# A change to a kernel

A Trainium2 kernel in raw Bass. Each change is traced through the code before it is run; then its result is given, and at the end why.

## The kernel

This version passes the check below. Parts that the changes do not touch are left out, as marked.

~~~python
from contextlib import ExitStack
import concourse.bass as bass
from concourse import mybir
F32 = mybir.dt.float32
F32R = mybir.dt.float32r
BF16 = mybir.dt.bfloat16
I32 = mybir.dt.int32
ALU = mybir.AluOpType
ACT = mybir.ActivationFunctionType
AX = mybir.AxisListType
RED = bass.bass_isa.ReduceOp
P = 128
# ... lines 13 to 15 left out
STRIPS = 4
# ... lines 17 to 19 left out
    N, F = x.shape
    TILES = N // P
    GROUPS = N // ROWS
    FK = F // P
# ... lines 24 to 34 left out
            ident=sb("ident", [P, P]), identb=sb("identb", [P, P], BF16),
# ... lines 36 to 48 left out
def project(nc, dims, x, w, keep, wh_rows, r_row, dsh_row):
    F, TILES, FK, FE = dims["F"], dims["TILES"], dims["FK"], dims["FE"]
    SLOTS = 2
    ident, identb, s_all, d_all = keep["ident"], keep["identb"], keep["s"], keep["d"]
    q_all, f_all, ext, flag, whsum = keep["q"], keep["f"], keep["ext"], keep["flag"], keep["whsum"]
    with ExitStack() as ctx:
# ... lines 55 to 64 left out
        wh = sb("wh", [P, SLOTS, FE])
# ... lines 66 to 69 left out
        bias = sb("bias", [P, 2])
# ... lines 71 to 75 left out
        ps_w = ctx.enter_context(nc.psum_tensor("ps_w", [P, SLOTS, 512], F32))
# ... lines 77 to 106 left out
                def store(i, k):
                    sp.wait_ge(wh_ready, i * SLOTS + k + 1 + SLOTS)
                    sp.dma_start(wh_rows[bass.ds((i * SLOTS + k) * P, P), :], wh[:, k, :]).then_inc(wh_stored[k], 16)
# ... lines 110 to 219 left out
def attend(nc, dims, adj, keep, wh_rows, att_rows, r_row, dsh_row):
    F, TILES, GROUPS, FE, NCH = (dims[k] for k in ("F", "TILES", "GROUPS", "FE", "NCH"))
# ... lines 222 to 226 left out
    identb, ident = keep["identb"], keep["ident"]
    q_all, f_all, flag = keep["q"], keep["f"], keep["flag"]
    with ExitStack() as ctx:
        def sb(name, shape, dt=F32):
            return ctx.enter_context(nc.sbuf_tensor(name, shape, dt))
# ... lines 232 to 244 left out
        acc = ctx.enter_context(nc.psum_tensor("acc", [P, STRIPS, 512], F32))
        turned = ctx.enter_context(nc.psum_tensor("turned", [P, CHUNK, 1024], BF16))
# ... lines 247 to 265 left out
        with nc.Block() as block:
# ... lines 267 to 309 left out
            def _(pe):
                def turn(n, m, k):
                    if k == 0:
                        pe.wait_ge(mask_ready, n + 1)
                    pe.wait_ge(q_made, n * CHUNK + k + 1)
                    for s in range(STRIPS):
                        last = nc.tensor.transpose(turned[:, k, s * P:(s + 1) * P], mask[:, m, s, k * P:(k + 1) * P], identb[:, :])
                    last.then_inc(turn_done, 1)
                def products(n, c, g, k, first=False, final=False):
# ... lines 319 to 330 left out
                    for s in range(STRIPS):
                        cols = slice(s * P, (s + 1) * P)
                        last = nc.tensor.matmul(acc[:, s, 0:FE], q_lo[:, k, cols], g_hi[:, bass.ds(j, 1), :].rearrange("p a f -> p (a f)"),
# ... lines 334 to 385 left out
            def _(act):
# ... lines 387 to 400 left out
                def body(base, g_out=None):
                    for k in range(BODY):
                        high_part(base + k, k)
                        if g_out is not None and k == 3:
                            evacuate(g_out)
# ... lines 406 to 422 left out
def split_parts(nc, dims, keep, wh_rows, g_hi, g_lo, adj_sb):
    TILES, FE = dims["TILES"], dims["FE"]
    f_all = keep["f"]
    SLOTS, PER = 2, 4
    with ExitStack() as ctx:
# ... lines 428 to 438 left out
        with nc.Block() as block:
# ... lines 440 to 448 left out
            def _(act):
                with act.Fori(0, STEPS) as i:
                    for k in range(SLOTS):
                        act.wait_ge(rows_in[k], i * 16 + 16)
                        for t in range(PER):
                            tile = i * (SLOTS * PER) + (k * PER + t)
                            nc.scalar.activation(g_hi[:, bass.ds(tile, 1), :].rearrange("p a f -> p (a f)"), slot(k)[:, t, :], ACT.Copy,
                                                 scale=f_all[:, bass.ds(tile, 1)]).then_inc(hi_made, 1)
# ... lines 457 to 468 left out
def slow_path(nc, dims, adj, keep, wh_rows, att_rows, dsh_row, sem, sb, buf, acc, turned):
    F, TILES, FE = dims["F"], dims["TILES"], dims["FE"]
    W = CHUNK * P
    C = dims["N"] // W
    ident, s_all, ext = keep["ident"], keep["s"], keep["ext"]
# ... lines 474 to 479 left out
    mx = sb("sl_mx", [P, C])
    row = sb("sl_row", [P, 6])
    in1, in2, stored = sem("sl_in1"), sem("sl_in2"), sem("sl_stored")
# ... lines 483 to 486 left out
    turn, wt_done, prod = sem("sl_turn"), sem("sl_wt_done"), sem("sl_prod")
# ... lines 488 to 517 left out
    def tensor(pe):
        with pe.Fori(0, TILES) as t:
            with pe.Fori(0, C) as c:
                n = t * C + c
                pe.wait_ge(pick2, n + 1)
                for k in range(CHUNK):
                    last = nc.tensor.transpose(ps_t[:, k * P:(k + 1) * P], picked[:, k * P:(k + 1) * P], ident[:, :])
                last.then_inc(turn, 1)
                pe.wait_ge(wt_done, n + 1)
                for k in range(CHUNK):
                    last = nc.tensor.matmul(acc[:, 0, 0:FE], wt[:, k * P:(k + 1) * P], whc[:, k, :],
# ... lines 529 to 535 left out
    def vector(dve):
# ... lines 537 to 539 left out
        with dve.Fori(0, TILES) as t:
            with dve.Fori(0, C) as c:
                dve.wait_ge(in1, (t * C + c) * 32 + 32)
                neighbours(dsh, pick1, t * C + c + 1)
                nc.vector.tensor_reduce(mx[:, bass.ds(c, 1)], picked, AX.X, ALU.max).then_inc(max_done, 1)
            def step(i, ins):
                ins.then_inc(row_step, 1)
                dve.wait_ge(row_step, t * 6 + (i + 7))
# ... lines 548 to 555 left out
            dve.wait_ge(stored, t * 16 + 16)
            nc.vector.memset(total, 0.0).then_inc(zeroed, 1)
            with dve.Fori(0, C) as c:
                n = t * C + c
                dve.wait_ge(in2, n * 48 + 48)
                nc.vector.tensor_scalar(z, dsh, row[:, 0:1], row[:, 3:4], ALU.add, ALU.min).then_inc(z_done, 1)
                dve.wait_ge(z_done, n + 1)
                nc.vector.scalar_tensor_tensor(out=lz, in0=z, scalar=SLOPE, in1=z, op0=ALU.mult, op1=ALU.max).then_inc(lz_done, 1)
                dve.wait_ge(ex_done, n + 1)
                neighbours(ex, pick2, n + 1)
                dve.wait_ge(turn, n + 1)
# ... lines 567 to 570 left out
                nc.vector.tensor_tensor(total, total, acc[:, 0, 0:FE], ALU.add).then_inc(add_done, 1)
    return dict(sync=sync, pool=pool, tensor=tensor, scalar=scalar, vector=vector)
def fuse(nc, dims, x, w, keep, wh_rows, att_rows, out):
    F, TILES, GROUPS, FE, FK, N = (dims[k] for k in ("F", "TILES", "GROUPS", "FE", "FK", "N"))
    S = w["abp_w"].shape[0]
    DI = w["fe1_w"].shape[1]
    G1 = w["g1_w"].shape[1]
    ident, whsum = keep["ident"], keep["whsum"]
# ... lines 579 to 588 left out
    with ExitStack() as ctx:
        def sb(name, shape, dt=F32):
            return ctx.enter_context(nc.sbuf_tensor(name, shape, dt))
# ... lines 592 to 595 left out
        vec = {n: sb(n + "_bc", [P, w[n].shape[0]]) for n in spread}
        cpw = sb("cpw_bc", [P, S])
        cpb1 = sb("cpb1", [P, 1])
        d2 = sb("d2", [P, 1])
        half = sb("minus_half", [P, 1])
        prepare(nc, w, mats, bias_of, bias_at, NB, LO_ROW, hi, lo, brow, ones, vec, cpw, cpb1, d2, half)
        def rows(name, width, dt=F32):
            return sb(name, [P, STRIPS, width], dt)
        wh, xr, num = rows("wh_in", FE), rows("x_in", F), rows("att_in", FE)
        wht_hi, wht_lo = rows("wht_hi", F, F32R), rows("wht_lo", F, F32R)
        vt_hi, vt_lo = rows("vt_hi", DI, F32R), rows("vt_lo", DI, F32R)
        abt_hi, abt_lo = rows("abt_hi", S, F32R), rows("abt_lo", S, F32R)
        v, th = rows("v", DI), rows("th", DI)
        ab, e = rows("ab", S), rows("e", S)
        hs0 = rows("hs0", F)
        ha, hs, he, fused = rows("ha", F), rows("hs", F), rows("he", F), rows("fused", F)
        tg = rows("tg", F)
        cj = rows("cj", S)
        st = {n: rows("st_" + n, 6) for n in ("fe", "g", "f", "o")}
        mv = {n: rows("mv_" + n, 2) for n in ("fe", "g", "f", "o")}
        ve = {n: rows("ve_" + n, 3) for n in ("fe", "g", "f", "o")}
        sc = rows("sc", 8)
        ps = ctx.enter_context(nc.psum_tensor("ps", [P, 8, 512], F32))
        steps = ["in_wh", "in_x", "in_att",
# ... lines 620 to 623 left out
                 "t_g", "hi_g", "lo_g", "g2", "tg", "dl", "hh", "m", "f", "f_st", "f_mv", "f_ve", "f_rs", "f_nm", "f_xh", "f_g", "f_n", "y",
                 "o_st", "o_mv", "o_ve", "o_rs", "o_nm", "o_out", "settled", "stored"]
        dma_steps = ("in_wh", "in_x", "in_att", "stored")
        sems = {n: ctx.enter_context(nc.semaphore("fu_" + n)) for n in steps if n not in dma_steps}
        for n in dma_steps:
            for s in range(STRIPS):
                sems[n, s] = ctx.enter_context(nc.semaphore(f"fu_{n}{s}"))
        class Strip:
            def __init__(self, eng, g, s):
                self.eng, self.g, self.s = eng, g, s
            def need(self, *names):
                for n in names:
                    if n in dma_steps:
                        self.eng.wait_ge(sems[n, self.s], self.g * 16 + 32)
                    else:
                        self.eng.wait_ge(sems[n], self.g * STRIPS + (self.s + 1 + STRIPS))
            def free(self, *names):
                for n in names:
                    if n in dma_steps:
                        self.eng.wait_ge(sems[n, self.s], self.g * 16 + 16)
                    else:
                        self.eng.wait_ge(sems[n], self.g * STRIPS + (self.s + 1))
            def settle(self):
                self.eng.sem_inc(sems["settled"], 1)
            def done(self, name, ins):
                if name in dma_steps:
                    ins.then_inc(sems[name, self.s], 16)
                else:
                    ins.then_inc(sems[name], 1)
        with nc.Block() as block:
            @block.sync
            def _(sp):
                for n in steps:
                    if n in dma_steps:
                        for s in range(STRIPS):
                            sp.sem_inc(sems[n, s], 16)
                    else:
                        sp.sem_inc(sems[n], STRIPS)
        xg = x.rearrange("(g s p) f -> g s p f", s=STRIPS, p=P)
        whg = wh_rows.rearrange("(g s p) f -> g s p f", s=STRIPS, p=P)
        attg = att_rows.rearrange("(g s p) f -> g s p f", s=STRIPS, p=P)
        outg = out.rearrange("(g s p) f -> g s p f", s=STRIPS, p=P)
        with nc.Block() as block:
            @block.sync
            def _(sp):
                with sp.Fori(0, GROUPS) as g:
                    for s in range(STRIPS):
                        k = Strip(sp, g, s)
                        k.free("hs0", "t_wh")
                        k.done("in_wh", sp.dma_start(wh[:, s, :], whg[bass.ds(g, 1), s].rearrange("g p f -> (g p) f")))
                    for s in range(STRIPS):
                        k = Strip(sp, g, s)
                        k.free("hn", "wr")
                        k.done("in_att", sp.dma_start(num[:, s, :], attg[bass.ds(g, 1), s].rearrange("g p f -> (g p) f")))
                    for s in range(STRIPS):
# ... lines 679 to 698 stand in the diff
                        nc.tensor.matmul(o, a_hi, hi[mat][:, i, c0:c1], start=False, stop=False)
# ... lines 700 to 819 stand in the diff
            def _(pool):
                def inverse_std(k, n):
                    k.need(n + "_mv")
                    k.settle()
                    k.done(n + "_ve", nc.gpsimd.tensor_scalar(ve[n][:, k.s, 0:1], mv[n][:, k.s, 1:2], EPS, None, ALU.add))
                    k.need(n + "_ve")
                    k.done(n + "_rs", nc.gpsimd.tensor_tensor(ve[n][:, k.s, 1:2], ve[n][:, k.s, 0:1], half[:, :], ALU.pow))
                    k.need(n + "_rs")
# ... lines 828 to 954 stand in the diff
    with ExitStack() as ctx:
        def sb(name, shape, dt=F32):
            return ctx.enter_context(nc.sbuf_tensor(name, shape, dt))
        def sem(name):
            return ctx.enter_context(nc.semaphore(name))
        raw = sb("raw", [P, SLOTS, WIDE])
        braw = sb("braw", [LO_ROW + 1, NB])
        bhi = sb("bhi", [LO_ROW + 1, NB], F32R)
        small = sb("small", [P, 2])
        araw = sb("araw", [LO_ROW + 1, cpw.shape[1]])
        raw_in = [sem(f"wp_raw_in{k}") for k in range(SLOTS)]
        vec_in = sem("wp_vec_in")
        bias_in = sem("wp_bias_in")
        cleared = sem("wp_cleared")
        hi_made = sem("wp_hi_made")
        lo_made = sem("wp_lo_made")
        bias_hi = sem("wp_bias_hi")
        summed = sem("wp_summed")
        done = sem("wp_done")
        S = cpw.shape[1]
        DT = bias_at["W_bcdt"] + 2 * S
        n_vec = len(vec) + 3
        n_bias = 2 * len(mats) + 2
        with nc.Block() as block:
            @block.sync
            def _(sp):
                for i, (n, (m, k, c)) in enumerate(mats.items()):
                    if i >= SLOTS:
                        sp.wait_ge(lo_made, i - SLOTS + 1)
                    sp.dma_start(raw[:, i % SLOTS, 0:k * c].rearrange("p (k c) -> p k c", k=k),
                                 m.rearrange("(k p) c -> p k c", p=P)).then_inc(raw_in[i % SLOTS], 16)
            @block.scalar
            def _(act):
# ... lines 988 to 994 left out
                for n, t in vec.items():
                    act.dma_start(t[:, :], w[n].partition_broadcast(P)).then_inc(vec_in, 16)
                act.dma_start(cpw[:, :], w["cp_w"].rearrange("s o -> (s o)").partition_broadcast(P)).then_inc(vec_in, 16)
                act.dma_start(small[:, 0:1], w["cp_b"].partition_broadcast(P)).then_inc(vec_in, 16)
                act.dma_start(small[:, 1:2], w["D"].partition_broadcast(P)).then_inc(vec_in, 16)
                for i, (n, (m, k, c)) in enumerate(mats.items()):
                    act.wait_ge(raw_in[i % SLOTS], 16 * (i // SLOTS + 1))
                    nc.scalar.copy(hi[n][:, :, :].rearrange("p k c -> p (k c)"), raw[:, i % SLOTS, 0:k * c]).then_inc(hi_made, 1)
                act.wait_ge(summed, 2)
                act.wait_ge(cleared, 1)
                nc.scalar.copy(brow[0:1, :], braw[0:1, :]).then_inc(bias_hi, 1)
                nc.scalar.copy(bhi[LO_ROW:LO_ROW + 1, :], braw[LO_ROW:LO_ROW + 1, :]).then_inc(bias_hi, 1)
# ... lines 1007 to 1011 left out
            def _(dve):
                nc.vector.memset(ones[:, :].bitcast(F32), 1.0).then_inc(done, 1)
                for i, (n, (m, k, c)) in enumerate(mats.items()):
                    dve.wait_ge(hi_made, i + 1)
                    nc.vector.tensor_tensor(lo[n][:, :, :].rearrange("p k c -> p (k c)"), raw[:, i % SLOTS, 0:k * c],
                                            hi[n][:, :, :].rearrange("p k c -> p (k c)").bitcast(F32), ALU.subtract).then_inc(lo_made, 1)
                dve.wait_ge(bias_in, 16 * n_bias)
                for r in (0, LO_ROW):
                    nc.vector.tensor_tensor(braw[r:r + 1, DT:DT + S], braw[r:r + 1, DT:DT + S], araw[r:r + 1, :], ALU.add).then_inc(summed, 1)
                dve.wait_ge(vec_in, 16 * n_vec)
                nc.vector.tensor_scalar(cpb1[:, :], small[:, 0:1], 1.0, None, ALU.add).then_inc(done, 1)
                nc.vector.tensor_scalar(d2[:, :], small[:, 1:2], 2.0, None, ALU.mult).then_inc(done, 1)
                dve.wait_ge(bias_hi, 2)
                nc.vector.tensor_tensor(brow[LO_ROW:LO_ROW + 1, :], braw[LO_ROW:LO_ROW + 1, :], bhi[LO_ROW:LO_ROW + 1, :].bitcast(F32),
                                        ALU.subtract).then_inc(done, 1)
# ... lines 1027 to 1044 left out
~~~

## The check

Each version is built for the chip and then run in the instruction-level simulator with its race detector on. The run must end, and the outputs must be finite and agree with the reference within bounds. A version can fail by a data race, a semaphore race, a deadlock, NaN or inf, wrong values, a read of memory that it has not written, or a refusal by the build. The simulator fills memory that was never written with NaN and refuses most reads of bytes that still belong to an earlier tile.

## Change 1, to the kernel above

~~~diff
--- before.py
+++ after.py
@@ -679,20 +679,22 @@
                         k = Strip(sp, g, s)
                         k.free("y")
                         k.done("in_x", sp.dma_start(xr[:, s, :], xg[bass.ds(g, 1), s].rearrange("g p f -> (g p) f")))
+            half_of = dict(t_wh=0, fe1=1, bc=0, t_fe=1, fe2=0, t_ab=1, abp=0, t_hs0=1, hz_h=0, hz_z=1, t_u=0, out=1,
+                           t_co=0, g1=1, t_g=0, g2=1)
+            def bank(name, k):
+                return ps[:, half_of[name] * STRIPS + k.s, :]
+            def blocks(t, k, n):
+                return [t[:, k.s, i * P:(i + 1) * P] for i in range(n)]
             @block.tensor
             def _(pe):
-                place = {n: i for i, n in enumerate(
-                    ("t_wh", "fe1", "bc", "t_ab", "abp", "t_fe", "fe2", "t_hs0", "hz_h", "hz_z", "t_u", "out", "t_co", "g1", "t_g", "g2"))}
-                def bank(name, s):
-                    return ps[:, place[name] % 2 * STRIPS + s, :]
-                def turn(k, name, blocks):
-                    for i, b in enumerate(blocks):
-                        last = nc.tensor.transpose(bank(name, k.s)[:, i * P:(i + 1) * P], b, ident[:, :])
+                def turn(k, name, parts):
+                    for i, b in enumerate(parts):
+                        last = nc.tensor.transpose(bank(name, k)[:, i * P:(i + 1) * P], b, ident[:, :])
                     k.done(name, last)
                 def product(k, name, mat, left_hi, left_lo, c0=0, c1=None):
                     _, nk, nc_ = mats[mat]
                     c1 = nc_ if c1 is None else c1
-                    o = bank(name, k.s)[:, 0:c1 - c0]
+                    o = bank(name, k)[:, 0:c1 - c0]
                     nc.tensor.matmul(o, ones[:, :], brow[:, bias_at[mat] + c0:bias_at[mat] + c1], start=True, stop=False)
                     for i in range(nk):
                         a_hi, a_lo = left_hi[:, k.s, i * P:(i + 1) * P], left_lo[:, k.s, i * P:(i + 1) * P]
@@ -700,120 +702,143 @@
                         nc.tensor.matmul(o, a_hi, lo[mat][:, i, c0:c1], start=False, stop=False)
                         last = nc.tensor.matmul(o, a_lo, hi[mat][:, i, c0:c1], start=False, stop=i == nk - 1)
                     k.done(name, last)
+                def t_wh(k):
+                    k.need("in_wh")
+                    k.free("lo_g")
+                    turn(k, "t_wh", blocks(wh, k, FK))
+                def fe1(k):
+                    k.need("lo_wh")
+                    k.free("tg")
+                    product(k, "fe1", "fe1_w", wht_hi, wht_lo)
+                def bc(k):
+                    product(k, "bc", "W_bcdt", wht_hi, wht_lo)
+                def t_fe(k):
+                    k.need("fe_v")
+                    turn(k, "t_fe", blocks(v, k, DI // P))
+                def fe2(k):
+                    k.need("lo_fe", "ab")
+                    product(k, "fe2", "fe2_w", vt_hi, vt_lo)
+                def t_ab(k):
+                    turn(k, "t_ab", [ab[:, k.s, :]])
+                def abp(k):
+                    k.need("lo_ab", "he")
+                    product(k, "abp", "abp_w", abt_hi, abt_lo)
+                def t_hs0(k):
+                    k.need("hs0")
+                    turn(k, "t_hs0", blocks(hs0, k, FK))
+                def hz(k):
+                    k.need("lo_hs0")
+                    product(k, "hz_h", "W_hz", wht_hi, wht_lo, 0, DI)
+                    product(k, "hz_z", "W_hz", wht_hi, wht_lo, DI, 2 * DI)
+                def t_u(k):
+                    k.need("u")
+                    turn(k, "t_u", blocks(v, k, DI // P))
+                def out_(k):
+                    k.need("lo_u")
+                    product(k, "out", "out_w", vt_hi, vt_lo)
+                def t_co(k):
+                    k.need("hs", "ha")
+                    turn(k, "t_co", blocks(ha, k, FK) + blocks(hs, k, FK))
+                def g1(k):
+                    k.need("lo_co")
+                    product(k, "g1", "g1_w", vt_hi, vt_lo)
+                def t_g(k):
+                    k.need("g_v")
+                    turn(k, "t_g", blocks(v, k, G1 // P))
+                def g2(k):
+                    k.need("lo_g")
+                    product(k, "g2", "g2_w", vt_hi, vt_lo)
                 with pe.Fori(0, GROUPS) as g:
-                    strips = [Strip(pe, g, s) for s in range(STRIPS)]
-                    for k in strips:
-                        k.need("in_wh")
-                        k.free("lo_g")
-                        turn(k, "t_wh", [wh[:, k.s, i * P:(i + 1) * P] for i in range(FK)])
-                    for k in strips:
-                        k.need("lo_wh")
-                        k.free("tg")
-                        product(k, "fe1", "fe1_w", wht_hi, wht_lo)
-                    for k in strips:
-                        product(k, "bc", "W_bcdt", wht_hi, wht_lo)
-                    for k in strips:
-                        k.need("ab", "fe_xh")
-                        turn(k, "t_ab", [ab[:, k.s, :]])
-                    for k in strips:
-                        k.need("lo_ab")
-                        product(k, "abp", "abp_w", abt_hi, abt_lo)
-                    for k in strips:
-                        k.need("fe_v")
-                        turn(k, "t_fe", [v[:, k.s, i * P:(i + 1) * P] for i in range(DI // P)])
-                    for k in strips:
-                        k.need("lo_fe", "hs0")
-                        product(k, "fe2", "fe2_w", vt_hi, vt_lo)
-                    for k in strips:
-                        turn(k, "t_hs0", [hs0[:, k.s, i * P:(i + 1) * P] for i in range(FK)])
-                    for k in strips:
-                        k.need("lo_hs0", "he")
-                        product(k, "hz_h", "W_hz", wht_hi, wht_lo, 0, DI)
-                    for k in strips:
-                        product(k, "hz_z", "W_hz", wht_hi, wht_lo, DI, 2 * DI)
-                    for k in strips:
-                        k.need("u")
-                        turn(k, "t_u", [v[:, k.s, i * P:(i + 1) * P] for i in range(DI // P)])
-                    for k in strips:
-                        k.need("lo_u")
-                        product(k, "out", "out_w", vt_hi, vt_lo)
-                    for k in strips:
-                        k.need("hs", "ha")
-                        turn(k, "t_co", [t[:, k.s, i * P:(i + 1) * P] for t in (ha, hs) for i in range(FK)])
-                    for k in strips:
-                        k.need("lo_co")
-                        product(k, "g1", "g1_w", vt_hi, vt_lo)
-                    for k in strips:
-                        k.need("g_v")
-                        turn(k, "t_g", [v[:, k.s, i * P:(i + 1) * P] for i in range(G1 // P)])
-                    for k in strips:
-                        k.need("lo_g")
-                        product(k, "g2", "g2_w", vt_hi, vt_lo)
-            def bank_of(i, s):
-                return ps[:, i % 2 * STRIPS + s, :]
+                    a, b, c, d = (Strip(pe, g, s) for s in range(STRIPS))
+                    t_wh(a), t_wh(b), fe1(a), t_wh(c), fe1(b), t_wh(d), fe1(c), fe1(d)
+                    bc(a), bc(b), bc(c), t_fe(a), bc(d), t_fe(b)
+                    fe2(a), t_ab(a), t_fe(c), fe2(b), t_ab(b), t_fe(d), abp(a), fe2(c), t_ab(c), abp(b)
+                    t_hs0(a), fe2(d), t_ab(d), abp(c), t_hs0(b)
+                    hz(a), abp(d), t_hs0(c), hz(b), t_hs0(d), hz(c), t_u(a), hz(d), t_u(b)
+                    out_(a), t_u(c), out_(b), t_u(d), out_(c), t_co(a), out_(d), t_co(b)
+                    g1(a), t_co(c), g1(b), t_co(d), g1(c), t_g(a), g1(d)
+                    g2(a), t_g(b), g2(b), t_g(c), g2(c), t_g(d), g2(d)
             @block.scalar
             def _(act):
-                def high(k, name, src_step, dst, src, width, scale=1.0):
-                    k.need(src_step)
-                    k.done(name, nc.scalar.activation(dst[:, k.s, 0:width], src[:, 0:width], ACT.Copy, scale=scale))
-                with act.Fori(0, GROUPS) as g:
-                    strips = [Strip(act, g, s) for s in range(STRIPS)]
-                    for k in strips:
-                        k.free("hz_z")
-                        high(k, "hi_wh", "t_wh", wht_hi, bank_of(0, k.s), F)
-                    for k in strips:
-                        k.need("fe_nm")
-                        k.done("fe_xh", nc.scalar.activation(v[:, k.s, :], bank_of(1, k.s), ACT.Identity,
-                                                             scale=ve["fe"][:, k.s, 1:2], bias=ve["fe"][:, k.s, 2:3]))
-                    for k in strips:
-                        k.need("mx")
-                        k.done("e", nc.scalar.activation(e[:, k.s, :], bank_of(2, k.s)[:, 2 * S:3 * S], ACT.Exp,
-                                                         bias=sc[:, k.s, 0:1], accum_out=sc[:, k.s, 1:2]))
-                    for k in strips:
-                        high(k, "hi_ab", "t_ab", abt_hi, bank_of(3, k.s), S)
-                    for k in strips:
-                        k.need("fe_n")
-                        k.done("fe_th", nc.scalar.activation(th[:, k.s, :], v[:, k.s, :], ACT.Tanh, scale=0.5))
-                    for k in strips:
-                        high(k, "hi_fe", "t_fe", vt_hi, bank_of(5, k.s), DI, 0.5)
-                    for k in strips:
-                        high(k, "hi_hs0", "t_hs0", wht_hi, bank_of(7, k.s), F)
-                    for k in strips:
-                        k.need("fe2")
-                        k.done("he", nc.scalar.copy(he[:, k.s, :], bank_of(6, k.s)[:, 0:F]))
-                    for k in strips:
-                        k.need("hz_z", "fe_v")
-                        k.done("z_th", nc.scalar.activation(th[:, k.s, :], bank_of(9, k.s), ACT.Tanh, scale=0.5))
-                    for k in strips:
-                        k.need("fe2")
-                        high(k, "hi_u", "t_u", vt_hi, bank_of(10, k.s), DI, 0.5)
-                    for k in strips:
-                        k.need("out", "c1")
-                        k.done("hs", nc.scalar.activation(hs[:, k.s, :], bank_of(11, k.s)[:, 0:F], ACT.Copy, scale=sc[:, k.s, 4:5]))
-                    for k in strips:
-                        high(k, "hi_co", "t_co", vt_hi, bank_of(12, k.s), G1)
-                    for k in strips:
-                        k.need("g_nm")
-                        k.done("g_xh", nc.scalar.activation(v[:, k.s, :], bank_of(13, k.s), ACT.Identity,
-                                                            scale=ve["g"][:, k.s, 1:2], bias=ve["g"][:, k.s, 2:3]))
-                    for k in strips:
-                        k.need("g_n")
-                        k.done("g_th", nc.scalar.activation(th[:, k.s, :], v[:, k.s, :], ACT.Tanh, scale=0.5))
-                    for k in strips:
-                        high(k, "hi_g", "t_g", vt_hi, bank_of(14, k.s), G1, 0.5)
-                    for k in strips:
-                        k.need("g2")
-                        k.done("tg", nc.scalar.activation(tg[:, k.s, :], bank_of(15, k.s)[:, 0:F], ACT.Tanh, scale=0.5))
-                    for k in strips:
-                        k.need("f_nm")
-                        k.done("f_xh", nc.scalar.activation(fused[:, k.s, :], fused[:, k.s, :], ACT.Identity,
-                                                            scale=ve["f"][:, k.s, 1:2], bias=ve["f"][:, k.s, 2:3]))
-                    for k in strips:
-                        k.need("o_nm")
-                        k.done("o_out", nc.scalar.activation(fused[:, k.s, :], fused[:, k.s, :], ACT.Identity,
-                                                             scale=ve["o"][:, k.s, 1:2], bias=ve["o"][:, k.s, 2:3]))
-                        k.need("o_out")
-                        k.done("stored", act.dma_start(outg[bass.ds(g, 1), k.s].rearrange("g p f -> (g p) f"), fused[:, k.s, :]))
+                def high(k, name, dst, width, scale=1.0):
+                    k.need("t_" + name)
+                    k.done("hi_" + name, nc.scalar.activation(dst[:, k.s, 0:width], bank("t_" + name, k)[:, 0:width], ACT.Copy, scale=scale))
+                def normal(k, n, dst, src):
+                    k.need(n + "_nm")
+                    k.done({"fe": "fe_xh", "g": "g_xh", "f": "f_xh", "o": "o_out"}[n],
+                           nc.scalar.activation(dst, src, ACT.Identity, scale=ve[n][:, k.s, 1:2], bias=ve[n][:, k.s, 2:3]))
+                def hi_wh(k):
+                    k.free("hz_z")
+                    high(k, "wh", wht_hi, F)
+                def fe_xh(k):
+                    k.free("t_g")
+                    normal(k, "fe", v[:, k.s, :], bank("fe1", k))
+                def e_(k):
+                    k.need("mx")
+                    k.done("e", nc.scalar.activation(e[:, k.s, :], bank("bc", k)[:, 2 * S:3 * S], ACT.Exp,
+                                                     bias=sc[:, k.s, 0:1], accum_out=sc[:, k.s, 1:2]))
+                def fe_th(k):
+                    k.need("fe_n")
+                    k.done("fe_th", nc.scalar.activation(th[:, k.s, :], v[:, k.s, :], ACT.Tanh, scale=0.5))
+                def hi_fe(k):
+                    k.free("g2")
+                    high(k, "fe", vt_hi, DI, 0.5)
+                def hi_ab(k):
+                    high(k, "ab", abt_hi, S)
+                def he_(k):
+                    k.need("fe2")
+                    k.free("f")
+                    k.done("he", nc.scalar.copy(he[:, k.s, :], bank("fe2", k)[:, 0:F]))
+                def hi_hs0(k):
+                    high(k, "hs0", wht_hi, F)
+                def z_th(k):
+                    k.need("hz_z", "fe_v")
+                    k.done("z_th", nc.scalar.activation(th[:, k.s, :], bank("hz_z", k), ACT.Tanh, scale=0.5))
+                def hi_u(k):
+                    high(k, "u", vt_hi, DI, 0.5)
+                def hs_(k):
+                    k.need("out", "c1")
+                    k.done("hs", nc.scalar.activation(hs[:, k.s, :], bank("out", k)[:, 0:F], ACT.Copy, scale=sc[:, k.s, 4:5]))
+                def hi_co(k):
+                    high(k, "co", vt_hi, G1)
+                def g_xh(k):
+                    normal(k, "g", v[:, k.s, :], bank("g1", k))
+                def g_th(k):
+                    k.need("g_n")
+                    k.done("g_th", nc.scalar.activation(th[:, k.s, :], v[:, k.s, :], ACT.Tanh, scale=0.5))
+                def hi_g(k):
+                    high(k, "g", vt_hi, G1, 0.5)
+                def tg_(k):
+                    k.need("g2")
+                    k.free("m")
+                    k.done("tg", nc.scalar.activation(tg[:, k.s, :], bank("g2", k)[:, 0:F], ACT.Tanh, scale=0.5))
+                def f_xh(k):
+                    normal(k, "f", fused[:, k.s, :], fused[:, k.s, :])
+                def store(k):
+                    normal(k, "o", fused[:, k.s, :], fused[:, k.s, :])
+                    k.need("o_out")
+                    k.done("stored", act.dma_start(outg[bass.ds(k.g, 1), k.s].rearrange("g p f -> (g p) f"), fused[:, k.s, :]))
+                def body(g, tail):
+                    a, b, c, d = (Strip(act, g, s) for s in range(STRIPS))
+                    prev = [Strip(act, g - 1, s) for s in range(STRIPS)]
+                    def last(step, i):
+                        if tail:
+                            step(prev[i])
+                    hi_wh(a), hi_wh(b), hi_wh(c), hi_wh(d)
+                    fe_xh(a), fe_xh(b), fe_xh(c), fe_th(a), fe_xh(d)
+                    e_(a), fe_th(b), e_(b), last(f_xh, 0), fe_th(c), e_(c), hi_fe(a), fe_th(d), e_(d), last(f_xh, 1)
+                    hi_fe(b), he_(a), hi_ab(a), hi_fe(c), he_(b), hi_ab(b), hi_fe(d), he_(c), hi_ab(c), hi_hs0(a)
+                    he_(d), hi_ab(d), hi_hs0(b), last(f_xh, 2), z_th(a), hi_hs0(c), last(f_xh, 3), z_th(b), hi_hs0(d), z_th(c), hi_u(a), z_th(d), hi_u(b)
+                    hs_(a), hi_u(c), last(store, 0), hs_(b), hi_u(d), last(store, 1), hs_(c), hi_co(a), last(store, 2), hs_(d), hi_co(b), last(store, 3)
+                    hi_co(c), g_xh(a), hi_co(d), g_th(a), g_xh(b), g_th(b), g_xh(c), hi_g(a), g_th(c), g_xh(d)
+                    hi_g(b), tg_(a), g_th(d), hi_g(c), tg_(b), hi_g(d), tg_(c), tg_(d)
+                body(0, False)
+                with act.Fori(1, GROUPS) as g:
+                    body(g, True)
+                for s in range(STRIPS):
+                    f_xh(Strip(act, GROUPS - 1, s))
+                for s in range(STRIPS):
+                    store(Strip(act, GROUPS - 1, s))
                 for s in range(STRIPS):
                     act.wait_ge(sems["stored", s], 16 * (GROUPS + 1))
             @block.gpsimd
@@ -828,127 +853,182 @@
                     k.settle()
                     k.done(n + "_nm", nc.gpsimd.tensor_scalar(ve[n][:, k.s, 2:3], mv[n][:, k.s, 0:1], ve[n][:, k.s, 1:2], -1.0,
                                                               ALU.mult, ALU.mult))
-                with pool.Fori(0, GROUPS) as g:
-                    strips = [Strip(pool, g, s) for s in range(STRIPS)]
-                    for k in strips:
-                        inverse_std(k, "fe")
-                    for k in strips:
-                        inverse_std(k, "g")
-                    for k in strips:
-                        k.need("hs", "ha", "he")
-                        k.done("dl", nc.gpsimd.tensor_tensor(ha[:, k.s, :], ha[:, k.s, :], hs[:, k.s, :], ALU.subtract))
-                        k.done("hh", nc.gpsimd.tensor_tensor(he[:, k.s, :], he[:, k.s, :], hs[:, k.s, :], ALU.add))
-                    for k in strips:
+                def fe_n(k):
+                    k.need("fe_g")
+                    k.done("fe_n", nc.gpsimd.tensor_tensor(v[:, k.s, :], v[:, k.s, :], vec["fe_ln_b"][:, :], ALU.add))
+                def f_n(k):
+                    k.need("f_g")
+                    k.done("f_n", nc.gpsimd.tensor_tensor(fused[:, k.s, :], fused[:, k.s, :], vec["ln_b"][:, :], ALU.add))
+                def y(k):
+                    k.need("f_n", "in_x")
+                    k.done("y", nc.gpsimd.tensor_tensor(fused[:, k.s, :], fused[:, k.s, :], xr[:, k.s, :], ALU.add))
+                def differences(k):
+                    k.need("hs", "ha", "he", "t_co")
+                    k.done("dl", nc.gpsimd.tensor_tensor(ha[:, k.s, :], ha[:, k.s, :], hs[:, k.s, :], ALU.subtract))
+                    k.done("hh", nc.gpsimd.tensor_tensor(he[:, k.s, :], he[:, k.s, :], hs[:, k.s, :], ALU.add))
+                def body(g, tail):
+                    a, b, c, d = (Strip(pool, g, s) for s in range(STRIPS))
+                    prev = [Strip(pool, g - 1, s) for s in range(STRIPS)] if tail else []
+                    inverse_std(a, "fe"), inverse_std(b, "fe"), fe_n(a), inverse_std(c, "fe"), fe_n(b), inverse_std(d, "fe"), fe_n(c), fe_n(d)
+                    for k in prev:
                         inverse_std(k, "f")
-                    for k in strips:
+                    for k in prev:
+                        f_n(k), y(k)
+                    for k in prev:
                         inverse_std(k, "o")
+                    differences(a), differences(b)
+                    inverse_std(a, "g"), differences(c), inverse_std(b, "g"), differences(d), inverse_std(c, "g"), inverse_std(d, "g")
+                body(0, False)
+                with pool.Fori(1, GROUPS) as g:
+                    body(g, True)
+                prev = [Strip(pool, GROUPS - 1, s) for s in range(STRIPS)]
+                for k in prev:
+                    inverse_std(k, "f")
+                for k in prev:
+                    f_n(k), y(k)
+                for k in prev:
+                    inverse_std(k, "o")
             @block.vector
             def _(dve):
-                def low(k, name, hi_step, dst, src, hi_t, width, scale=1.0):
-                    k.need(hi_step)
-                    k.done(name, nc.vector.scalar_tensor_tensor(out=dst[:, k.s, 0:width], in0=src[:, 0:width], scalar=scale,
-                                                                in1=hi_t[:, k.s, 0:width].bitcast(F32), op0=ALU.mult, op1=ALU.subtract))
-                def moments(strips, n, src):
-                    for k in strips:
-                        k.need({"fe": "fe1", "g": "g1", "f": "f", "o": "y"}[n])
-                        k.done(n + "_st", nc.vector.bn_stats(st[n][:, k.s, :], src(k)))
-                    for k in strips:
-                        k.need(n + "_st")
-                        k.settle()
-                        k.done(n + "_mv", nc.vector.bn_aggr(mv[n][:, k.s, :], st[n][:, k.s, :]))
-                def scale_shift(strips, n, t, gain, shift):
-                    for k in strips:
-                        k.need(n + "_xh")
-                        k.done(n + "_g", nc.vector.tensor_tensor(t[:, k.s, :], t[:, k.s, :], vec[gain][:, :], ALU.mult))
-                    for k in strips:
-                        k.need(n + "_g")
-                        k.done(n + "_n", nc.vector.tensor_tensor(t[:, k.s, :], t[:, k.s, :], vec[shift][:, :], ALU.add))
-                def twice_silu(strips, n):
-                    for k in strips:
-                        k.need(n + "_th")
-                        k.done(n + "_v", nc.vector.scalar_tensor_tensor(out=v[:, k.s, :], in0=th[:, k.s, :], scalar=1.0, in1=v[:, k.s, :],
-                                                                        op0=ALU.add, op1=ALU.mult))
-                with dve.Fori(0, GROUPS) as g:
-                    strips = [Strip(dve, g, s) for s in range(STRIPS)]
-                    for k in strips:
-                        low(k, "lo_wh", "hi_wh", wht_lo, bank_of(0, k.s), wht_hi, F)
-                    moments(strips, "fe", lambda k: bank_of(1, k.s))
-                    for k in strips:
-                        k.need("bc")
-                        k.done("mx", nc.vector.tensor_reduce(sc[:, k.s, 0:1], bank_of(2, k.s)[:, 2 * S:3 * S], AX.X, ALU.max, negate=True))
-                    scale_shift(strips, "fe", v, "fe_ln_g", "fe_ln_b")
-                    for k in strips:
-                        k.need("e")
-                        k.done("es", nc.vector.reciprocal(sc[:, k.s, 2:3], sc[:, k.s, 1:2]))
-                    for k in strips:
-                        k.free("cd")
-                        k.done("cd", nc.vector.scalar_tensor_tensor(out=cj[:, k.s, :], in0=bank_of(2, k.s)[:, S:2 * S], scalar=1.0, in1=cpw[:, :],
-                                                                    op0=ALU.mult, op1=ALU.mult, accum_out=sc[:, k.s, 3:4]))
-                    for k in strips:
-                        k.need("es")
-                        k.done("ab", nc.vector.scalar_tensor_tensor(out=ab[:, k.s, :], in0=e[:, k.s, :], scalar=sc[:, k.s, 2:3],
-                                                                    in1=bank_of(2, k.s)[:, 0:S], op0=ALU.mult, op1=ALU.mult))
-                    for k in strips:
-                        k.need("cd")
-                        k.done("c1", nc.vector.tensor_tensor(sc[:, k.s, 4:5], sc[:, k.s, 3:4], cpb1[:, :], ALU.add))
-                    for k in strips:
-                        low(k, "lo_ab", "hi_ab", abt_lo, bank_of(3, k.s), abt_hi, S)
-                    twice_silu(strips, "fe")
-                    for k in strips:
-                        k.need("abp")
-                        k.done("hs0", nc.vector.tensor_tensor(hs0[:, k.s, :], bank_of(4, k.s)[:, 0:F], wh[:, k.s, 0:F], ALU.mult))
-                    for k in strips:
-                        low(k, "lo_fe", "hi_fe", vt_lo, bank_of(5, k.s), vt_hi, DI, 0.5)
-                    for k in strips:
-                        low(k, "lo_hs0", "hi_hs0", wht_lo, bank_of(7, k.s), wht_hi, F)
-                    for k in strips:
+                def low(k, name, dst, hi_t, width, scale=1.0):
+                    k.need("hi_" + name)
+                    k.done("lo_" + name, nc.vector.scalar_tensor_tensor(
+                        out=dst[:, k.s, 0:width], in0=bank("t_" + name, k)[:, 0:width], scalar=scale,
+                        in1=hi_t[:, k.s, 0:width].bitcast(F32), op0=ALU.mult, op1=ALU.subtract))
+                def moments(k, n, made, src):
+                    k.need(made)
+                    k.done(n + "_st", nc.vector.bn_stats(st[n][:, k.s, :], src))
+                def mean_var(k, n):
+                    k.need(n + "_st")
+                    k.settle()
+                    k.done(n + "_mv", nc.vector.bn_aggr(mv[n][:, k.s, :], st[n][:, k.s, :]))
+                def gain(k, n, t, by):
+                    k.need(n + "_xh")
+                    k.done(n + "_g", nc.vector.tensor_tensor(t[:, k.s, :], t[:, k.s, :], vec[by][:, :], ALU.mult))
+                def twice_silu(k, n):
+                    k.need(n + "_th")
+                    k.done(n + "_v", nc.vector.scalar_tensor_tensor(out=v[:, k.s, :], in0=th[:, k.s, :], scalar=1.0, in1=v[:, k.s, :],
+                                                                    op0=ALU.add, op1=ALU.mult))
+                def lo_wh(k):
+                    low(k, "wh", wht_lo, wht_hi, F)
+                def fe_st(k):
+                    moments(k, "fe", "fe1", bank("fe1", k))
+                def fe_mv(k):
+                    mean_var(k, "fe")
+                def fe_g(k):
+                    gain(k, "fe", v, "fe_ln_g")
+                def mx(k):
+                    k.need("bc")
+                    k.done("mx", nc.vector.tensor_reduce(sc[:, k.s, 0:1], bank("bc", k)[:, 2 * S:3 * S], AX.X, ALU.max, negate=True))
+                def c_dot(k):
+                    k.need("e")
+                    k.free("cd")
+                    k.done("cd", nc.vector.scalar_tensor_tensor(out=cj[:, k.s, :], in0=bank("bc", k)[:, S:2 * S], scalar=1.0, in1=cpw[:, :],
+                                                                op0=ALU.mult, op1=ALU.mult, accum_out=sc[:, k.s, 3:4]))
+                def ab_(k):
+                    k.done("es", nc.vector.reciprocal(sc[:, k.s, 2:3], sc[:, k.s, 1:2]))
+                    k.need("es")
+                    k.done("ab", nc.vector.scalar_tensor_tensor(out=ab[:, k.s, :], in0=e[:, k.s, :], scalar=sc[:, k.s, 2:3],
+                                                                in1=bank("bc", k)[:, 0:S], op0=ALU.mult, op1=ALU.mult))
+                def c1(k):
+                    k.need("cd")
+                    k.done("c1", nc.vector.tensor_tensor(sc[:, k.s, 4:5], sc[:, k.s, 3:4], cpb1[:, :], ALU.add))
+                def fe_v(k):
+                    twice_silu(k, "fe")
+                def lo_fe(k):
+                    low(k, "fe", vt_lo, vt_hi, DI, 0.5)
+                def lo_ab(k):
+                    low(k, "ab", abt_lo, abt_hi, S)
+                def hs0_(k):
+                    k.need("abp")
+                    k.done("hs0", nc.vector.tensor_tensor(hs0[:, k.s, :], bank("abp", k)[:, 0:F], wh[:, k.s, 0:F], ALU.mult))
+                def lo_hs0(k):
+                    low(k, "hs0", wht_lo, wht_hi, F)
+                def attention(ks):
+                    for k in ks:
                         k.need("in_att")
                         k.done("nn", nc.vector.tensor_scalar(sc[:, k.s, 5:6], num[:, k.s, F:F + 1], 0.0, None, ALU.is_equal))
-                    for k in strips:
+                    for k in ks:
                         k.need("nn")
                         k.done("ws", nc.vector.scalar_tensor_tensor(out=sc[:, k.s, 6:7], in0=sc[:, k.s, 5:6], scalar=float(N),
                                                                     in1=num[:, k.s, F:F + 1], op0=ALU.mult, op1=ALU.add))
-                    for k in strips:
+                    for k in ks:
                         k.need("ws")
                         k.done("wr", nc.vector.reciprocal(sc[:, k.s, 7:8], sc[:, k.s, 6:7]))
-                    for k in strips:
+                    for k in ks:
                         k.done("hn", nc.vector.scalar_tensor_tensor(out=ha[:, k.s, :], in0=whsum[:, :], scalar=sc[:, k.s, 5:6],
                                                                     in1=num[:, k.s, 0:F], op0=ALU.mult, op1=ALU.add))
-                    for k in strips:
+                    for k in ks:
                         k.need("wr", "hn")
                         k.done("ha", nc.vector.tensor_scalar(ha[:, k.s, :], ha[:, k.s, :], sc[:, k.s, 7:8], None, ALU.mult))
-                    for k in strips:
-                        k.need("z_th")
-                        k.done("w", nc.vector.scalar_tensor_tensor(out=v[:, k.s, :], in0=th[:, k.s, :], scalar=1.0, in1=bank_of(9, k.s),
-                                                                   op0=ALU.add, op1=ALU.mult))
-                    for k in strips:
-                        k.need("w")
-                        k.done("u", nc.vector.scalar_tensor_tensor(out=v[:, k.s, :], in0=v[:, k.s, :], scalar=d2[:, :], in1=bank_of(8, k.s),
-                                                                   op0=ALU.add, op1=ALU.mult))
-                    for k in strips:
-                        low(k, "lo_u", "hi_u", vt_lo, bank_of(10, k.s), vt_hi, DI, 0.5)
-                    for k in strips:
-                        low(k, "lo_co", "hi_co", vt_lo, bank_of(12, k.s), vt_hi, G1)
-                    moments(strips, "g", lambda k: bank_of(13, k.s))
-                    scale_shift(strips, "g", v, "g_ln_g", "g_ln_b")
-                    twice_silu(strips, "g")
-                    for k in strips:
-                        low(k, "lo_g", "hi_g", vt_lo, bank_of(14, k.s), vt_hi, G1, 0.5)
-                    for k in strips:
-                        k.need("tg", "dl")
-                        k.done("m", nc.vector.scalar_tensor_tensor(out=tg[:, k.s, :], in0=tg[:, k.s, :], scalar=1.0, in1=ha[:, k.s, :],
-                                                                   op0=ALU.add, op1=ALU.mult))
-                    for k in strips:
-                        k.need("m", "hh")
-                        k.free("stored")
-                        k.done("f", nc.vector.scalar_tensor_tensor(out=fused[:, k.s, :], in0=tg[:, k.s, :], scalar=0.5, in1=he[:, k.s, :],
-                                                                   op0=ALU.mult, op1=ALU.add))
-                    moments(strips, "f", lambda k: fused[:, k.s, :])
-                    scale_shift(strips, "f", fused, "ln_g", "ln_b")
-                    for k in strips:
-                        k.need("f_n", "in_x")
-                        k.done("y", nc.vector.tensor_tensor(fused[:, k.s, :], fused[:, k.s, :], xr[:, k.s, :], ALU.add))
-                    moments(strips, "o", lambda k: fused[:, k.s, :])
+                def u_(k):
+                    k.need("z_th")
+                    k.done("w", nc.vector.scalar_tensor_tensor(out=v[:, k.s, :], in0=th[:, k.s, :], scalar=1.0, in1=bank("hz_z", k),
+                                                               op0=ALU.add, op1=ALU.mult))
+                    k.need("w")
+                    k.done("u", nc.vector.scalar_tensor_tensor(out=v[:, k.s, :], in0=v[:, k.s, :], scalar=d2[:, :], in1=bank("hz_h", k),
+                                                               op0=ALU.add, op1=ALU.mult))
+                def lo_u(k):
+                    low(k, "u", vt_lo, vt_hi, DI, 0.5)
+                def lo_co(k):
+                    low(k, "co", vt_lo, vt_hi, G1)
+                def g_st(k):
+                    moments(k, "g", "g1", bank("g1", k))
+                def g_mv(k):
+                    mean_var(k, "g")
+                def g_gn(k):
+                    gain(k, "g", v, "g_ln_g")
+                    k.need("g_g")
+                    k.done("g_n", nc.vector.tensor_tensor(v[:, k.s, :], v[:, k.s, :], vec["g_ln_b"][:, :], ALU.add))
+                def g_v(k):
+                    twice_silu(k, "g")
+                def lo_g(k):
+                    low(k, "g", vt_lo, vt_hi, G1, 0.5)
+                def m(k):
+                    k.need("tg", "dl")
+                    k.done("m", nc.vector.scalar_tensor_tensor(out=tg[:, k.s, :], in0=tg[:, k.s, :], scalar=1.0, in1=ha[:, k.s, :],
+                                                               op0=ALU.add, op1=ALU.mult))
+                def f(k):
+                    k.need("m", "hh")
+                    k.free("stored")
+                    k.done("f", nc.vector.scalar_tensor_tensor(out=fused[:, k.s, :], in0=tg[:, k.s, :], scalar=0.5, in1=he[:, k.s, :],
+                                                               op0=ALU.mult, op1=ALU.add))
+                def f_st(k):
+                    moments(k, "f", "f", fused[:, k.s, :])
+                def f_mv(k):
+                    mean_var(k, "f")
+                def f_g(k):
+                    gain(k, "f", fused, "ln_g")
+                def o_st(k):
+                    moments(k, "o", "y", fused[:, k.s, :])
+                def o_mv(k):
+                    mean_var(k, "o")
+                def body(g, tail):
+                    a, b, c, d = (Strip(dve, g, s) for s in range(STRIPS))
+                    prev = [Strip(dve, g - 1, s) for s in range(STRIPS)]
+                    def last(step, *of):
+                        for i in of if tail else ():
+                            step(prev[i])
+                    lo_wh(a), lo_wh(b), last(m, 0), lo_wh(c), last(m, 1), lo_wh(d)
+                    fe_st(a), fe_mv(a), last(m, 2), fe_st(b), fe_mv(b), fe_g(a), fe_st(c), fe_mv(c), fe_g(b), last(m, 3)
+                    fe_st(d), fe_mv(d), fe_g(c), mx(a), last(f, 0), fe_g(d), mx(b), last(f, 1), last(f_st, 0), c_dot(a), ab_(a)
+                    mx(c), fe_v(a), last(f, 2), last(f_st, 1), last(f_mv, 0, 1), c_dot(b), ab_(b), fe_v(b), mx(d), lo_fe(a)
+                    c_dot(c), ab_(c), fe_v(c), lo_fe(b), lo_ab(a), c_dot(d), ab_(d), fe_v(d), lo_fe(c), lo_ab(b), hs0_(a), lo_fe(d)
+                    lo_ab(c), hs0_(b), lo_hs0(a), lo_ab(d), hs0_(c), lo_hs0(b), hs0_(d), lo_hs0(c), lo_hs0(d)
+                    last(f, 3), last(f_st, 2, 3), last(f_mv, 2, 3)
+                    c1(a), c1(b), c1(c), c1(d)
+                    last(f_g, 0, 1), u_(a), last(f_g, 2, 3), u_(b), lo_u(a), attention([a, b]), u_(c), lo_u(b), u_(d)
+                    lo_u(c), attention([c, d]), lo_u(d), last(o_st, 0), last(o_mv, 0), lo_co(a), last(o_st, 1), last(o_mv, 1), lo_co(b), lo_co(c)
+                    last(o_st, 2), last(o_mv, 2), g_st(a), g_mv(a), lo_co(d), last(o_st, 3), last(o_mv, 3)
+                    g_gn(a), g_st(b), g_mv(b), g_v(a), g_gn(b), g_st(c), g_mv(c), g_v(b), lo_g(a), g_gn(c), g_st(d), g_mv(d), g_v(c), lo_g(b), g_gn(d)
+                    g_v(d), lo_g(c), lo_g(d)
+                body(0, False)
+                with dve.Fori(1, GROUPS) as g:
+                    body(g, True)
+                prev = [Strip(dve, GROUPS - 1, s) for s in range(STRIPS)]
+                for step in (m, f, f_st, f_mv, f_g, o_st, o_mv):
+                    for k in prev:
+                        step(k)
 def prepare(nc, w, mats, bias_of, bias_at, NB, LO_ROW, hi, lo, brow, ones, vec, cpw, cpb1, d2, half):
     WIDE = max(k * c for _, k, c in mats.values())
     SLOTS = 2
~~~

### Trace

1. The diff, hunk by hunk.
- `half_of`, `bank` and `blocks` become shared. Each step maps to PSUM half 0 (banks 0 to 3) or half 1 (banks 4 to 7), plus the strip. The order t_fe, fe2, t_ab, abp replaces t_ab, abp, t_fe, fe2.
- Tensor queue: loops over strips become a hand-interleaved order over a, b, c, d. The waits are moved into step functions.
- Scalar queue: the same treatment. Group g-1's `f_xh` and `store` move into body g. New waits include `k.free("f")` in `he_`, `k.free("m")` in `tg_`, `k.free("t_g")` and `k.free("g2")`.
- Pool queue: takes over `fe_n`, `f_n` and `y`. The f and o statistics of g-1 run in body g.
- Vector queue: interleaved order. m, f, f_st, f_mv, f_g, o_st and o_mv of g-1 run in body g, with an epilogue after the loop.

2. Does any PSUM bank get overwritten under a reader? Per strip, the tensor order alternates halves: t_wh 0, fe1 1, bc 0, t_fe 1, fe2 0, t_ab 1, abp 0, t_hs0 1, hz_h 0, hz_z 1, t_u 0, out 1, t_co 0, g1 1, t_g 0, g2 1.
- t_wh over t_g: `k.free("lo_g")`. fe1 over g2: `k.free("tg")`.
- bc over t_wh: fe1 already needed lo_wh. t_fe over fe1: fe_v follows fe_xh, which follows fe_st.
- fe2 over bc: `k.need("lo_fe", "ab")`. The cd read sits ahead of es and ab on the vector queue, which the Trainium skill's PSUM page calls strict FIFO, and ab waits for es.
- t_ab over t_fe: fe2 needed lo_fe. abp over fe2: `k.need("lo_ab", "he")`. t_hs0 over t_ab: abp needed lo_ab.
- hz_h over abp: hs0 was needed by t_hs0. hz_z over t_hs0: lo_hs0. t_u over hz_h and out over hz_z: u follows w, which follows z_th.
- t_co over t_u: out needed lo_u. g1 over out: hs. t_g over t_co: lo_co. g2 over g1: g_v.
All banks are covered.

3. Can the scalar and vector engines read one bank at the same time? The bc bank goes mx, then e (`k.need("mx")`), then cd (`k.need("e")`). On hz_z, w needs z_th. On each transposed bank, lo needs hi. These pairs are ordered.

4. Are shared counters still filled in strip order? A step's semaphore is raised by one engine, in order a, b, c, d; for example he is raised at he_(a), he_(b), he_(c), he_(d). fe_n, f_n and y are now raised by pool only. `settled` is raised from two engines, but no printed line waits on it.

5. SBUF reuse within a strip:
- v: fe_xh frees t_g, w comes after z_th (needs hz_z and fe_v), and g_xh comes after the g chain.
- vt_hi: hi_fe frees g2; hi_u follows t_u, which follows fe2 on the tensor queue, whose matmuls complete in program order.
- wht_hi: hi_wh frees hz_z; hi_hs0 follows t_hs0, after fe1 and bc.
- ha: `differences` needs t_co before overwriting, and f(g-1), which waits for m(g-1), precedes `attention` of g on the vector queue.
- tg and he: `k.free("f")` in `he_`, which stands ahead of `tg_` on the scalar queue. fused: `k.free("stored")` in f, with the g-1 strip.
No unordered overwrite appears.

6. First trip, `body(0, False)`. The counters start at 4 from the `sem_inc(sems[n], STRIPS)` block. With g = 0, he_ on strip s waits f >= s + 1 and is satisfied by the initial 4. tg_ waits m >= s + 1, also satisfied. The tail calls are skipped. The vector order lo_ab(d), hs0_(c), lo_hs0(b), hs0_(d) is fed by the scalar order he_(d), hi_ab(d), and nothing blocks. This body can run through to lo_g(d).

7. Trip g = 1, with the tail on. Does each new `free` have its producer early enough on the vector queue? The counter f stands at 4, since body 0 issued no f.
- he_(a) waits f >= 1*4 + 1 = 5. `last(f, 0)` stands right after mx(a), before c_dot(a). It precedes everything that depends on he_(a).
- he_(b) waits f >= 6. `last(f, 1)` follows mx(b). It is early enough.
- he_(c) waits f >= 7. `last(f, 2)` follows fe_v(a). It is early enough.
- he_(d) waits f >= 8. That increment comes from `last(f, 3)`, in the line `last(f, 3), last(f_st, 2, 3), last(f_mv, 2, 3)`. This line stands after `lo_ab(c), hs0_(b), lo_hs0(a), lo_ab(d), hs0_(c), lo_hs0(b), hs0_(d), lo_hs0(c), lo_hs0(d)`.

8. Can the vector queue reach `last(f, 3)` without he_(d)? On the scalar queue the line is `he_(d), hi_ab(d), hi_hs0(b), ...`. The vector `lo_ab(d)` does `k.need("hi_" + name)`, that is hi_ab >= 1*4 + 3 + 1 + 4 = 12. The twelfth increment belongs to hi_ab(d), queued behind he_(d). The scalar sequence stops at he_(d)'s wait, so hi_ab stays at 11. The vector queue therefore stops at lo_ab(d), with f = 7.
A second path closes the same loop: hs0_(d) needs abp(d), and abp has `k.need("lo_ab", "he")`.
The cycle is scalar he_(d), waiting for vector f of strip d in group 0, which is queued behind vector lo_ab(d), waiting for scalar hi_ab(d), queued behind he_(d). No other engine raises f.

9. Could another increment lift f to 8? The start gives 4, and strips 0 to 2 of group 0 give 7. The only other calls are in the epilogue after the loop. None helps.

10. Does g = 1 exist? The definition of `ROWS` is not printed, but the view `"(g s p) f -> g s p f"` with s = 4 and p = 128 makes 512 rows per group. `split_parts` covers `SLOTS * PER` = 8 tiles per trip, so at least 1024 rows, hence at least two groups. N itself is left out. With a single group step 7 would not occur.

11. Remaining places. The m tail: `last(m, 3)` comes before fe_st(d) and needs only dl and tg of group 0. `tg_(d)` of g frees m(g-1, d), issued far earlier. Stores need o_nm, and y frees in_x; these show no cycle. Pool operands (ve, mv, half, v, fused, xr, vec, ha, he, hs) are all SBUF, so pool never touches PSUM. Names such as `blocks`, `bank` and `normal` are defined before use.

12. Weighing. Banks, counters and buffers hold through body 0. At g = 1, the wait `k.free("f")` in he_(d) depends on an f queued behind lo_ab(d), which depends on the instruction after that wait. The cycle is independent of timing, so the forecast is a deadlock; the only reservation is the unprinted group count.

Verdict before the run: it deadlocks (chance of passing: 5 in 100).

### Result

The version deadlocked.

~~~text
DeadlockException: Deadlock detected!
simulate(): machine quiescent with 14 timeline(s) still parked — deadlock:
  Core 0: ACT waits for DVE, DVE waits for ACT.
  The program has branches, so an instruction said to be still to come may never run.
  Core 0: ACT is stuck at I-3656 (TensorCopy, kernel.py:791): fu_f (Sem239) is 7 and must be >= 8. DVE I-4530 (TensorScalarPtr, kernel.py:994) adds 1 on each pass of its loop, and DVE is stuck in that loop at I-4618; 7 more instructions would add to it.
~~~

## Trying a fix

Step 8: ACT I-3656 is `he_(d)`, with `fu_f` at 7, needing 8; DVE I-4618 is likely `lo_ab(d)`. Step 11 misses the same slip: `f_xh` of strips 2 and 3, and every `store`, need statistics queued behind dependants. A repair must put the statistics first.

~~~diff
--- before.py
+++ after.py
@@ -1015,10 +1015,10 @@
                     mx(c), fe_v(a), last(f, 2), last(f_st, 1), last(f_mv, 0, 1), c_dot(b), ab_(b), fe_v(b), mx(d), lo_fe(a)
                     c_dot(c), ab_(c), fe_v(c), lo_fe(b), lo_ab(a), c_dot(d), ab_(d), fe_v(d), lo_fe(c), lo_ab(b), hs0_(a), lo_fe(d)
+                    last(f, 3), last(f_st, 2, 3), last(f_mv, 2, 3)
                     lo_ab(c), hs0_(b), lo_hs0(a), lo_ab(d), hs0_(c), lo_hs0(b), hs0_(d), lo_hs0(c), lo_hs0(d)
-                    last(f, 3), last(f_st, 2, 3), last(f_mv, 2, 3)
                     c1(a), c1(b), c1(c), c1(d)
                     last(f_g, 0, 1), u_(a), last(f_g, 2, 3), u_(b), lo_u(a), attention([a, b]), u_(c), lo_u(b), u_(d)
-                    lo_u(c), attention([c, d]), lo_u(d), last(o_st, 0), last(o_mv, 0), lo_co(a), last(o_st, 1), last(o_mv, 1), lo_co(b), lo_co(c)
-                    last(o_st, 2), last(o_mv, 2), g_st(a), g_mv(a), lo_co(d), last(o_st, 3), last(o_mv, 3)
+                    lo_u(c), attention([c, d]), last(o_st, 0, 1, 2, 3), last(o_mv, 0, 1, 2, 3), lo_u(d), lo_co(a), lo_co(b), lo_co(c)
+                    g_st(a), g_mv(a), lo_co(d)
                     g_gn(a), g_st(b), g_mv(b), g_v(a), g_gn(b), g_st(c), g_mv(c), g_v(b), lo_g(a), g_gn(c), g_st(d), g_mv(d), g_v(c), lo_g(b), g_gn(d)
                     g_v(d), lo_g(c), lo_g(d)
~~~

`last(f, 3)` now precedes `lo_ab(d)`, and `f_mv` of strips 2 and 3 precedes `lo_hs0(c)`, so `he_(d)` and both `f_xh` calls can proceed. All `o_mv` calls precede `lo_u(d)`; their `y` inputs need only `f_g`, already queued, so no `store` waits on work behind itself. Strip order and the counts stay as they were. The risk is a race or a cycle in the tail that the deadlock hid; the traced queues show none. Chance of passing: 85 in 100.

The patched version passed the check.

The run confirms the two moves only together: the deadlock is gone and the outputs agree; the patched version was not run on a chip. The patch cures the fault, keeping the interleaving but holding `lo_u(d)` behind all the o statistics. "must put the statistics first" is too strong: later scalar calls would also break the `f_xh` and `store` cycles. "need only `f_g`" is false: `k.need("f_n", "in_x")` also waits for the load.

## Why change 1 failed

The deciding rule comes from the code: a wait on one in-order queue may not need an increment queued behind a step that waits for a later instruction of that queue. The same rule covers the `f_xh` and `store` cycles behind the first, which no run showed alone. Before the change, each trip issued its own `f` steps and stores, and `he` had no `k.free("f")`.

A chip would hang too: its scalar and vector queues are strict FIFO, and the Trainium skill's page on hangs lists unsatisfiable semaphore waits.

The trace in hindsight. The forecast was right; steps 7 and 8 decided it.

One sentence of step 11 is false: "Stores need o_nm, and y frees in_x; these show no cycle." `last(store, 0)` waits for `o_mv` of strip 0, queued after `lo_u(d)`, which needs `hi_u(d)`, queued after that store. The patched version removes this by placing every `last(o_st, ...)` and `last(o_mv, ...)` before `lo_u(d)`. The trace also passed over the `f_xh` calls of strips 2 and 3, whose `f_mv` stood after `lo_hs0(d)`.

Step 10 rested partly on the left-out N and `ROWS`; the result settles that a second group runs, since `fu_f` is awaited at 8.

To carry over. When the previous trip's tail steps are interleaved into in-order engine queues, follow each wait on a tail counter to the call that raises it, and check that nothing ahead of that call needs an instruction queued behind the wait; after one cycle is found, test the other tail steps the same way.
